# A change to a kernel

A Trainium2 kernel in raw Bass for eight cores. Each change is traced through the code before it is run; then its result is given, and at the end why.

## The inputs

The reference program's inputs, by name, type and shape, before any split over the cores:

~~~text
x: float32 [2, 512, 512]
ctx_2048: float32 [2, 1024, 512]
pos_BxS2: int32 [2, 1024]
itok_BxS_4096_4607: int32 [2, 512]
L0_xattn_Wq: float32 [2048, 512]
L0_xattn_Wk: float32 [512, 512]
L0_xattn_Wv: float32 [512, 512]
L0_xattn_Wo: float32 [512, 2048]
L0_xattn_q_norm_w: float32 [128]
L0_xattn_k_norm_w: float32 [128]
L0_ffn_gate_w: float32 [8, 512]
L0_ffn_w1: float32 [8, 352, 512]
L0_ffn_w2: float32 [8, 512, 352]
L0_ffn_w3: float32 [8, 352, 512]
L0_ffn_sw1: float32 [352, 512]
L0_ffn_sw2: float32 [512, 352]
L0_ffn_sw3: float32 [352, 512]
L0_ffn_expert_bias: float32 [8]
~~~

## The kernel

This version passes the check below. Parts that the changes do not touch are left out, as marked.

~~~python
from contextlib import ExitStack
import numpy as np
from concourse import mybir
F32, F32R, BF16, I32 = mybir.dt.float32, mybir.dt.float32r, mybir.dt.bfloat16, mybir.dt.int32
ACT, ALU, AX = mybir.ActivationFunctionType, mybir.AluOpType, mybir.AxisListType
CORES = 8
P = 128
B, S, D = 2, 512, 512
CTX = 1024
H, KVH, HD = 16, 4, 128
REP = H // KVH
DC = D // P
XB, CB = S // P, CTX // P
KT = XB + CB
# ... lines 15 to 18 left out
SCALE = 1.0 / float(np.sqrt(np.float32(HD)))
RMS_EPS, LN_EPS = 1e-6, 1e-5
HALF = HD // 2
E, TOP_K, F = 8, 2, 352
NF = -(-F // P)
FP = NF * P
W_EXP = 2 * DC * FP + NF * D
# ... lines 26 to 48 left out
STEPS = KVH * KT
RING = 3
# ... lines 51 to 58 left out
SW_AFTER = {n: -(-(n + 1) * FP // (2 * REP * P)) if n < 2 * DC else 0 for n in range(SW_PIECES)}
# ... lines 60 to 62 left out
HALVES = tuple(slice(j * D // 2, (j + 1) * D // 2) for j in range(2))
LAST_OUT = tuple((h, slice(0, D), h) for h in range(REP - 1)) + ((REP - 1, HALVES[0], 6), (REP - 1, HALVES[1], 3))
def two_pi_parts():
    left, parts = 2 * np.pi, []
    for _ in range(3):
        e = np.floor(np.log2(left)) - 7
        part = np.floor(left / 2.0 ** e) * 2.0 ** e
        parts.append(float(part))
        left -= part
    return parts + [float(np.float32(left))]
# ... lines 73 to 83 left out
def build(nc, x, ctxt, pos, wk, wv, wq, wo, normw, inv_freq, ident, wexp, sw13, sw2, gate, expert_bias, before, out):
    with ExitStack() as top:
        def sem(name):
            return top.enter_context(nc.semaphore(name))
        def sb(name, shape, dt=F32):
            return top.enter_context(nc.sbuf_tensor(name, shape, dt))
        def overlaid(name, shape):
# ... lines 91 to 94 left out
            return plain, sb(name, shape, F32R), short
# ... lines 96 to 98 left out
        vh, vl = kv[:, :, 2 * KEYS:3 * KEYS], kv[:, :, 3 * KEYS:4 * KEYS]
        q_plain, q, _ = overlaid("q", [P, KVH, 2, REP * P])
        xres = sb("xres", [P, D])
        idt = sb("idt", [P, P])
        ones = sb("ones", [P, P])
        minus = sb("minus", [P, P], F32R)
        gatew = sb("gatew", [P, DC, E])
        ebias = sb("ebias", [P, E])
        earlier = sb("earlier", [P, E, E])
        mhalf = sb("mhalf", [P, REP])
        posi = sb("posi", [P, KT], I32)
        posf = sb("posf", [P, KT])
        invf = sb("invf", [P, HALF])
        stats = sb("stats", [P, XB + len(HALVES), 6])
        mv = sb("mv", [P, XB + 1, 2])
        vare = sb("vare", [P, XB + 1])
        rstd = sb("rstd", [P, XB + 1])
        ss = sb("ss", [P, 2, REP])
        sse = sb("sse", [P, 2, REP])
        rr = sb("rr", [P, 2, REP])
        mx = sb("mx", [P, 2, REP, KC + 1])
# ... lines 120 to 125 stand in the diff
        warm = sb("warm", [P, 1])
        WORK = 22912
        work_plain, work, work_16 = overlaid("work", [P, WORK])
        def part(at, n, dt=F32):
            if dt == BF16:
                return work_16[:, 2 * at:2 * (at + n)]
            return (work if dt == F32R else work_plain)[:, at:at + n]
        W = DC * 512
        wkv = part(0, 4 * W, F32R).rearrange("p (k j c d) -> p k j c d", k=2, j=2, c=DC)
        wqs = part(4 * W, 2 * W, F32R).rearrange("p (j c d) -> p j c d", j=2, c=DC)
        at = 6 * W
        st = part(at, 3 * 2 * D, F32R).rearrange("p (s j c k) -> p s j c k", s=3, j=2, c=DC)
        at += 6 * D
        kn = part(at, 2 * 512).rearrange("p (j d) -> p j d", j=2)
        at += 1024
        sq = part(at, REP * HD)
        at += REP * HD
        A_EXPERT_END = at
        kc, ks = [part(at + 1024 * a, 1024).rearrange("p (j d) -> p j d", j=2) for a in range(2)]
        at += 2048
        cos = part(at, KT * HALF).rearrange("p (t d) -> p t d", t=KT)
        at += KT * HALF
        sin = part(at, KT * HALF).rearrange("p (t d) -> p t d", t=KT)
        at += KT * HALF
        tabs = part(at, 3 * 2 * HD).rearrange("p (j a d) -> p j a d", j=3, a=2)
        at += 6 * HD
        nw = part(at, 4 * HD).rearrange("p (k a d) -> p k a d", k=2, a=2)
        at += 4 * HD
        xring = part(at, 2 * D).rearrange("p (j d) -> p j d", j=2)
        at += 2 * D
# ... lines 156 to 160 left out
        at = 0
        p = part(at, RING * 512).rearrange("p (j k) -> p j k", j=RING)
        at += RING * 512
        ph = part(at, RING * 512, F32R).rearrange("p (j k) -> p j k", j=RING)
        at += RING * 512
        pl = part(at, RING * 512, F32R).rearrange("p (j k) -> p j k", j=RING)
        at += RING * 512
        wos = part(at, 2 * REP * D).rearrange("p (j h d) -> p j h d", j=2, h=REP)
        at += 2 * REP * D
        diagm = part(at, 2 * 512, F32R).rearrange("p (j k) -> p j k", j=2)
        xt_split = diagm.rearrange("p j (c k) -> p j c k", c=DC)
        at += 1024
        acc = part(at, 2 * 512).rearrange("p (j k) -> p j k", j=2)
        hs_split = part(at, 2 * FP, F32R).rearrange("p (j k) -> p j k", j=2)
        at += 1024
        oraw = part(at, 512)
        at += 512
        sw2_high = [part(at + f * D, D, F32R) for f in range(2)]
        at += 2 * D
        assert at == 6 * W
        assert at + W_EXP == A_EXPERT_END
        kv_places = kv_16[:, :, :].rearrange("p g k -> p (g k)")
        W_OUT = REP * D
        experts = [part(at + e * W_EXP // 2, W_EXP // 2, BF16) for e in range(2)] + [
            kv_places[:, 4 * W_OUT + e * W_EXP:4 * W_OUT + (e + 1) * W_EXP] for e in range(E - 2)]
        at += W_EXP
        EXPERT_AFTER = [-1, -1] + [(2 * W_OUT + (e + 1) * W_EXP // 2 - 1) // KV_G for e in range(E - 2)]
        sws, sw_low = [part(at, 2 * DC * FP, dt).rearrange("p (k c f) -> p k c f", k=2, c=DC) for dt in (F32, F32R)]
        sw_high = q[:, :, :, :].rearrange("p g j k -> p (g j k)")[:, 0:2 * DC * FP]\
            .rearrange("p (k c f) -> p k c f", k=2, c=DC)
        assert 2 * DC * FP <= (KVH - 1) * 2 * REP * P
        at += 2 * DC * FP
        sw2s, sw2_low = [part(at, NF * D, dt).rearrange("p (f d) -> p f d", f=NF) for dt in (F32, F32R)]
        at += NF * D
        sw2_high.append(part(at, D, F32R))
# ... lines 196 to 202 stand in the diff
        diag_w = part(at, E * P).rearrange("p (e k) -> p e k", e=E)
        at += E * P
        sil = part(at, 2 * FP).rearrange("p (j k) -> p j k", j=2)
        at += 2 * FP
        hs = part(at, FP)
        at += FP
        xe = part(at, D, BF16).rearrange("p (j c k) -> p j c k", j=2, c=DC)
        at += D
        hb = part(at, FP, BF16).rearrange("p (j k) -> p j k", j=2)
        at += FP
        above, tied = [part(at + a * E * E, E * E).rearrange("p (a b) -> p a b", a=E) for a in range(2)]
        at += 2 * E * E
        assert at <= 3 * RING * 512
        banks = top.enter_context(nc.psum_tensor("banks", [P, 8, 512], F32))
        ps_p, ps_t, ps_x = [banks[:, j] for j in (0, 1, 4, 5)], [banks[:, j] for j in (2, 3)], banks[:, 6]
        ps_s, ps_acc, ps_o, ps_gr, ps_m = [banks[:, j] for j in range(RING)], banks[:, 3], banks[:, 4], banks[:, 5], \
            [banks[:, j] for j in (6, 7)]
        ps_sums = [ps_gr] * (KVH - 1) + [ps_acc]
        ps_1, ps_3 = [banks[:, j] for j in (0, 2)], [banks[:, j] for j in (1, 6)]
        ps_y, ps_xt, ps_gate, ps_wb = banks[:, 4], [banks[:, j] for j in (5, 3)], banks[:, 6], \
            [banks[:, j] for j in (7, 3)]
        ps_h, ps_last = banks[:, 5], [banks[:, j] for j in (5, 3)]
        const_loaded, nw_loaded, small_loaded = sem("const_loaded"), sem("nw_loaded"), sem("small_loaded")
        idt_loaded = sem("idt_loaded")
        wk_loaded = [sem(f"wk_loaded{c}") for c in range(DC)]
        wv_loaded = [sem(f"wv_loaded{c}") for c in range(DC)]
        wq_loaded = [sem(f"wq_loaded{j}") for j in range(2)]
        c_loaded = [sem(f"c_loaded{j}") for j in range(2)]
        x_loaded = [sem(f"x_loaded{j}") for j in range(XB)]
        wo_loaded = [sem(f"wo_loaded{j}") for j in range(2)]
        sw_loaded = sem("sw_loaded")
        expert_loaded = [sem(f"expert_loaded{e}") for e in range(E)]
        stored = sem("stored")
        pos_f, ang_step, half_ready, sin_ready, sin_squared, cos_ready = (
            sem("pos_f"), sem("ang_step"), sem("half_ready"), sem("sin_ready"), sem("sin_squared"), sem("cos_ready"))
        made, nw_rot, tabs_done = sem("made"), sem("nw_rot"), sem("tabs_done")
        w_high, w_low, st_high, st_low = sem("w_high"), sem("w_low"), sem("st_high"), sem("st_low")
        wv_low = [sem(f"wv_low{j}") for j in range(2)]
        wq_low = [sem(f"wq_low{j}") for j in range(2)]
        stat_done, mv_done, vare_done, rstd_done = sem("stat_done"), sem("mv_done"), sem("vare_done"), sem("rstd_done")
        xn_done, x_turned = sem("xn_done"), sem("x_turned")
        unit_mm, v_mm = sem("unit_mm"), sem("v_mm")
        kn_copied, squared, rms_eps, rms_done = sem("kn_copied"), sem("squared"), sem("rms_eps"), sem("rms_done")
        direct_done, rot_done = sem("direct_done"), sem("rot_done")
        unit_turned, k_high, k_low, v_high, v_low = (
            sem("unit_turned"), sem("k_high"), sem("k_low"), sem("v_high"), sem("v_low"))
        max_mm, max_done, max_joined, diagm_done = sem("max_mm"), sem("max_done"), sem("max_joined"), sem("diagm_done")
        s_mm, p_done, ph_done, pl_done, pv_mm = sem("s_mm"), sem("p_done"), sem("ph_done"), sem("pl_done"), sem("pv_mm")
        acc_done, sums_mm, inv_done = sem("acc_done"), sem("sums_mm"), sem("inv_done")
        part_sums = sem("part_sums")
        sw_high_done, sw_low_done = sem("sw_high_done"), sem("sw_low_done")
        xt_high_done, xt_low_done = sem("xt_high_done"), sem("xt_low_done")
        hs_turned, hs_high_done, hs_low_done = sem("hs_turned"), sem("hs_high_done"), sem("hs_low_done")
# ... lines 256 to 261 stand in the diff
        def per_head(ap):
            return ap.rearrange("p (h d) -> p h d", d=HD)
        def tile_of(kind, i):
            if kind == "k":
                cols = slice(i * P, (i + 1) * P)
                return kh[:, :, cols], kl[:, :, cols]
            return per_head(q[:, i, 0]), per_head(q[:, i, 1])
        def diagonal(eng, dst, values, n):
            return eng.tensor_tensor(
                dst, idt[:, :].rearrange("p (h k) -> p h k", h=1).broadcast_to([P, n, P]),
                values.rearrange("p (h k) -> p h k", k=1).broadcast_to([P, n, P]), ALU.mult)
        def sw_piece(n):
            if n < 2 * DC:
                return tuple(w[:, n // DC, n % DC] for w in (sws, sw_high, sw_low))
            n -= 2 * DC
            return sw2s[:, n], sw2_high[n], sw2_low[:, n]
        def sums_of(ps):
            return ps.rearrange("p (h k) -> p h k", k=P)[:, :, 0:1].rearrange("p h a -> p (h a)")
        def bank(kind, i):
            return ps_p[PROJ.index((kind, i)) % len(ps_p)]
        def table(kind, i):
            return tabs[:, 2 if kind == "q" else i % 2]
        def tables_made(kind, i):
            return OWN + 2 if kind == "q" else i + 1 + (i > OWN)
        with nc.Block() as block:
            @block.sync
            def _(sp):
# ... lines 289 to 309 left out
                sp.dma_start(xres[:, :], x[:, 0]).then_inc(x_loaded[0], 16)
                sp.dma_start(idt[:, :], ident).then_inc(idt_loaded, 16)
# ... lines 312 to 334 left out
                sp.wait_ge(x_turned, XB)
# ... lines 336 to 340 left out
                for j, cols in enumerate(HALVES):
                    sp.wait_ge(y_added, j + 2)
                    sp.dma_start(out[:, cols], xres[:, cols]).then_inc(stored, 16)
                sp.wait_ge(stored, 16 * len(HALVES))
            @block.tensor
            def _(pe):
                def project(kind, i, first=0, last=DC):
# ... lines 348 to 359 left out
                    ps = bank(kind, i)
                    high, low = st[:, SLOT[tile], 0], st[:, SLOT[tile], 1]
                    for c in range(first, last):
                        pe.matmul(ps, high[:, c], weights[:, 0, c], start=(c == 0), stop=False)
                    for c in range(first, last):
# ... lines 365 to 368 left out
                        pe.matmul(ps, high[:, c], weights[:, 1, c], start=False, stop=False)
                    pe.wait_ge(st_low, tile + 1)
                    for c in range(first, last):
                        mm = pe.matmul(ps, low[:, c], weights[:, 0, c], start=False, stop=(c == DC - 1))
                    if last == DC:
                        mm.then_inc(v_mm if kind == "v" else unit_mm, 1)
                def first_keys():
                    ps, weights = bank("k", 0), wkv[:, 0]
                    high, low = st[:, SLOT[0], 0], st[:, SLOT[0], 1]
                    pe.wait_ge(st_high, 1)
                    for c in range(DC):
                        pe.wait_ge(w_high, c + 1)
                        pe.matmul(ps, high[:, c], weights[:, 0, c], start=(c == 0), stop=False)
                    pe.wait_ge(st_low, 1)
                    for c in range(DC):
                        pe.matmul(ps, low[:, c], weights[:, 0, c], start=False, stop=False)
                        pe.wait_ge(w_low, c + 1)
                        mm = pe.matmul(ps, high[:, c], weights[:, 1, c], start=False, stop=(c == DC - 1))
                    mm.then_inc(unit_mm, 1)
                def turn(kind, i):
# ... lines 389 to 395 left out
                    for h in range(REP):
                        cols = slice(h * P, (h + 1) * P)
                        pe.matmul(ps_t[u % 2][:, cols], kc[:, u % 2, cols], idt[:, :], start=True, stop=False,
                                  is_transpose=True)
                        mm = pe.matmul(ps_t[u % 2][:, cols], ks[:, u % 2, cols], idt[:, :], start=False, stop=True,
                                       is_transpose=True)
                    mm.then_inc(unit_turned, 1)
                def turn_x(m):
                    if m == 0:
                        pe.wait_ge(idt_loaded, 16)
                    pe.wait_ge(xn_done, m + 1)
                    if m:
                        pe.wait_ge(st_low, X_TILES[m - 1] + 1)
                    for c in range(DC):
                        cols = slice(c * P, (c + 1) * P)
                        mm = pe.transpose(ps_x[:, cols], xring[:, m % 2, cols], idt[:, :])
                    mm.then_inc(x_turned, 1)
                def maxima(g, k):
# ... lines 414 to 421 left out
                    for h in range(*heads):
                        at = (h - heads[0]) * n
                        mm = pe.matmul(ps_m[max_bank(j)][:, at:at + n], q[:, g, 0, h * P:(h + 1) * P],
                                       kh[:, g, first * P:last * P], start=True, stop=True)
                    mm.then_inc(max_mm, 1)
# ... lines 427 to 446 left out
                def values(s):
# ... lines 448 to 460 left out
                    pe.matmul(ps_o, vh[:, g, keys], pl[:, s % RING], start=False, stop=(kt == KT - 1)).then_inc(pv_mm, 1)
                def sums(g):
# ... lines 463 to 465 left out
                    for h in range(REP):
                        cols = slice(h * P, (h + 1) * P)
                        mm = pe.matmul(ps_sums[g][:, cols], acc[:, g % 2, cols], ones[:, :], start=True, stop=True)
                    mm.then_inc(sums_mm, 1)
                def last_sums():
                    pe.wait_ge(p_done, STEPS)
                    for h in range(REP):
                        cols = slice(h * P, (h + 1) * P)
                        mm = pe.matmul(ps_m[1][:, cols], p[:, (STEPS - 1) % RING, cols], ones[:, :],
                                       start=True, stop=True)
                    mm.then_inc(sums_mm, 1)
# ... lines 477 to 484 left out
                def project_out_last():
                    g = KVH - 1
                    pe.wait_ge(wo_loaded[g % 2], 16 * (g // 2 + 1))
                    for h, cols, ps in LAST_OUT:
# ... lines 489 to 491 left out
                        pe.matmul(banks[:, ps, 0:cols.stop - cols.start], oraw[:, h * P:(h + 1) * P],
                                  wos[:, g % 2, h, cols], start=True, stop=True).then_inc(out_mm, 1)
                def idle(ps, count):
                    for _ in range(count):
                        pe.matmul(ps, minus[:, :], minus[:, :].rearrange("p (a k) -> p a k", a=1)
# ... lines 497 to 504 left out
                    (project, "v", 5), (project, "k", 6), (turn, "k", 2), (project, "k", 7), (turn, "k", 3),
                    (turn, "q", 0), (project, "v", 6), (project, "q", 1), (project, "k", 8), (turn, "k", 4),
                    (turn, "k", 5), (maxima, 0, 0), (project, "v", 7), (maxima, 0, 1), (project, "q", 2),
                    (turn, "k", 6), (turn_x, 2), (maxima, 0, 2), (project, "v", 8), (maxima, 0, 3), (turn, "k", 7),
                    (project, "k", 9), (maxima, 0, 4), (turn_x, 3), (turn, "q", 1), (turn, "k", 8),
                    (project, "q", 3), (maxima, 0, 5), (project, "k", 10), (turn, "q", 2), (project, "k", 11),
                    (turn, "k", 9), (maxima, 0, 6), (project, "v", 9), (turn, "q", 3), (maxima, 0, 7),
                    (project, "v", 10), (turn, "k", 10), (maxima, 0, 8), (maxima, 0, 9), (turn, "k", 11),
                    (project, "v", 11, 0, 2), (maxima, 0, 10), (project, "v", 11, 2, 4), (maxima, 0, 11),
                ):
                    step(*what)
                for s in range(RING):
                    scores(s)
                for s in range(RING):
                    shift(s)
                for k in MAXIMA[0]:
                    maxima(1, k)
                for s in range(STEPS):
                    g, kt = divmod(s, KT)
                    if RING <= s + 2 < STEPS:
                        scores(s + 2)
                        shift(s + 2)
# ... lines 527 to 534 stand in the diff
                    if g:
                        if kt == 1:
# ... lines 537 to 542 stand in the diff
                for j in range(len(HALVES)):
# ... lines 544 to 550 stand in the diff
                for c in range(DC):
                    pe.wait_ge(xt_copied, c * len(HALVES) // DC + 1)
                    mm = pe.matmul(ps_gate[:, 0:E], xt[:, c], gatew[:, c], start=(c == 0), stop=(c == DC - 1))
                mm.then_inc(gated, 1)
                def up(r, weights, moving):
                    if r >= 2:
                        pe.wait_ge(h_done, r - 1)
                    for k in range(2):
                        ps = (ps_1, ps_3)[k][r % 2]
                        for f in range(NF):
                            cols = slice(f * P, (f + 1) * P)
                            for c in range(DC):
                                mm = pe.matmul(ps[:, cols], weights[:, k, c, cols], moving[:, c],
                                               start=(c == 0), stop=(c == DC - 1))
# ... lines 565 to 580 stand in the diff
                    mm.then_inc(hs_turned, 1)
                def shared_down():
                    pe.wait_ge(hs_low_done, 1)
                    for f in range(NF):
                        cols = slice(f * P, (f + 1) * P)
                        pe.matmul(ps_y, hs_split[:, 0, cols], sw2_high[f], start=False, stop=False)
                        pe.matmul(ps_y, hs_split[:, 0, cols], sw2_low[:, f], start=False, stop=False)
                        mm = pe.matmul(ps_y, hs_split[:, 1, cols], sw2_high[f], start=False, stop=(f == NF - 1))
                    mm.then_inc(down_mm, 1)
                def down(r, hidden, weights):
                    pe.wait_ge(h_done, r + 1)
                    last = r == E
                    for cols, ps in zip(HALVES, ps_last) if last else ((slice(0, D), ps_y),):
                        for f in range(NF):
                            mm = pe.matmul(ps[:, 0:cols.stop - cols.start], hidden[:, f * P:(f + 1) * P],
                                           weights[:, f, cols], start=(f == 0 and (r == 1 or last)),
                                           stop=(f == NF - 1 and last))
                        mm.then_inc(down_mm, 1)
                def expert_up(e):
                    pe.wait_ge(expert_loaded[e], 16)
                    pe.wait_ge(xe_done, e + 1)
                    up(1 + e, experts[e][:, 0:2 * DC * FP].rearrange("p (k c f) -> p k c f", k=2, c=DC), xe[:, e % 2])
                def expert_down(e):
                    down(1 + e, hb[:, e % 2],
                         experts[e][:, 2 * DC * FP:W_EXP].rearrange("p (f d) -> p f d", f=NF))
# ... lines 606 to 612 left out
                for e in range(E):
# ... lines 614 to 619 left out
                expert_down(E - 1)
            @block.scalar
            def _(act):
# ... lines 623 to 649 left out
                def sines(k):
                    tiles = ANGLE_PARTS[k]
                    act.wait_ge(ang_step, ANGLE_STEPS * (k + 1))
                    act.activation(turns[:, tiles], ang[:, tiles], ACT.Sin, scale=0.5).then_inc(half_ready, 1)
                    act.activation(sin[:, tiles], ang[:, tiles], ACT.Sin).then_inc(sin_ready, 1)
                def squares(kind, i):
# ... lines 656 to 661 left out
                    for h in range(REP):
                        cols = slice(h * HD, (h + 1) * HD)
                        act.activation(sq[:, cols], bank(kind, i)[:, cols], ACT.Square, scale=float(HD) ** -0.5,
                                       accum_out=ss[:, u % 2, h:h + 1]).then_inc(squared, 1)
                def normed(kind, i):
# ... lines 667 to 671 left out
                    for h in range(REP):
                        cols = slice(h * HD, (h + 1) * HD)
                        act.activation(kn[:, u % 2, cols], bank(kind, i)[:, cols], ACT.Copy,
                                       scale=rr[:, u % 2, h:h + 1]).then_inc(kn_copied, 1)
# ... lines 676 to 721 left out
                for s in range(STEPS):
# ... lines 723 to 727 left out
                    act.activation(p[:, s % RING], ps_s[s % RING], ACT.Exp, scale=SCALE).then_inc(p_done, 1)
                    if s >= RING:
                        act.wait_ge(pv_mm, s - RING + 1)
                    act.activation(ph[:, s % RING], ps_s[s % RING], ACT.Exp, scale=SCALE).then_inc(ph_done, 1)
                    if (g, kt) in SW_AT:
                        n = SW_AT[g, kt]
                        if SW_AFTER[n]:
                            act.wait_ge(s_mm, KT * SW_AFTER[n])
                        act.wait_ge(sw_loaded, 32)
                        copy(sw_piece(n)[1], sw_piece(n)[0]).then_inc(sw_high_done, 1)
                    if (g and kt == 0) or s == STEPS - 1:
                        done = g if kt == 0 else KVH
                        act.wait_ge(pv_mm, KT * done)
                        if done > 1:
                            act.wait_ge(out_mm, REP * (done - 1))
                        for cols in (slice(0, D),) if s < STEPS - 1 else [slice(h * P, (h + 1) * P) for h in range(REP)]:
                            copy(oraw[:, cols], ps_o[:, cols]).then_inc(o_copied, 1)
                act.activation(warm[:, :], ones[:, 0:1], ACT.Sigmoid)
                for j in range(len(HALVES)):
                    act.wait_ge(xt_turned, j + 1)
                    copy(xt[:, j * DC // 2:(j + 1) * DC // 2], ps_xt[j][:, 0:D // 2].rearrange("p (c k) -> p c k", k=P))\
                        .then_inc(xt_copied, 1)
                for j in range(len(HALVES)):
# ... lines 751 to 763 stand in the diff
            @block.gpsimd
            def _(pool):
                def rsqrt(m):
                    pool.wait_ge(mv_done, m + 1)
                    pool.tensor_scalar(vare[:, m:m + 1], mv[:, m, 1:2], LN_EPS, None, ALU.add).then_inc(vare_done, 1)
                    pool.wait_ge(vare_done, m + 1)
                    pool.tensor_tensor(rstd[:, m:m + 1], vare[:, m:m + 1], mhalf[:, 0:1], ALU.pow).then_inc(rstd_done, 1)
                def tables(i, j, k):
                    for a, src in ((0, cos), (1, sin)):
                        last = pool.tensor_tensor(
                            tabs[:, j, a].rearrange("p (a d) -> p a d", a=2),
                            src[:, i:i + 1, :].broadcast_to([P, 2, HALF]),
                            nw[:, k, a].rearrange("p (a d) -> p a d", a=2), ALU.mult)
                    last.then_inc(tabs_done, 1)
                def key_tables(i):
                    if i >= 2:
                        pool.wait_ge(rot_done, UNIT["k", i - 2] + 1)
                        pool.wait_ge(direct_done, UNIT["k", i - 2] + 1)
                    for k, tiles in enumerate(ANGLE_PARTS):
                        if i == tiles.start:
                            pool.wait_ge(sin_ready, k + 1)
# ... lines 785 to 796 left out
                def direct(kind, i):
# ... lines 798 to 802 left out
                    pool.tensor_tensor(per_head(kc[:, u % 2]), per_head(kn[:, u % 2]),
                                       table(kind, i)[:, 0:1, :].broadcast_to([P, REP, HD]), ALU.mult)\
                        .then_inc(direct_done, 1)
                def value_weights_low(c):
                    pool.wait_ge(w_high, DC + c + 1)
                    pool.tensor_tensor(wkv[:, 1, 1, c], wraw[1][:, c], wkv[:, 1, 0, c].bitcast(F32), ALU.subtract)\
                        .then_inc(wv_low[1], 1)
                def query_weights_low(g, c):
                    pool.wait_ge(w_high, DC * (2 + g) + c + 1)
                    pool.tensor_tensor(wqs[:, 1, c], wraw[g % 2][:, c], wqs[:, 0, c].bitcast(F32), ALU.subtract)\
# ... lines 813 to 818 left out
                pool.tensor_scalar(minus[:, :], ones[:, :], -1.0, None, ALU.mult).then_inc(made, 1)
                pool.wait_ge(nw_loaded, 16)
                pool.tensor_scalar(nw[:, :, 1, 0:HALF], nw[:, :, 0, HALF:HD], -1.0, None, ALU.mult).then_inc(nw_rot, 1)
# ... lines 822 to 833 left out
                    (rms, "q", 2), (query_weights_low, 3, 1), (key_tables, 9), (direct, "k", 8),
                    (query_weights_low, 3, 3), (key_tables, 10), (rms, "k", 9), (direct, "q", 2), (direct, "k", 9),
                    (rms, "q", 3), (key_tables, 11), (rms, "k", 10), (direct, "q", 3), (direct, "k", 10),
                    (rms, "k", 11), (direct, "k", 11),
                ):
                    step(*what)
                pool.wait_ge(v_mm, KT)
                pool.wait_ge(rot_done, NU)
                pool.wait_ge(direct_done, NU)
                pool.wait_ge(squared, REP * NU)
                for e in range(E):
                    if EXPERT_AFTER[e] < 0:
                        load_expert(e)
                for s in range(STEPS):
                    g, kt = divmod(s, KT)
                    pool.wait_ge(ph_done, s + 1)
                    if s >= RING:
                        pool.wait_ge(pv_mm, s - RING + 1)
                    pool.tensor_tensor(pl[:, s % RING], p[:, s % RING], ph[:, s % RING].bitcast(F32), ALU.subtract)\
                        .then_inc(pl_done, 1)
                    if g and kt == 1:
                        pool.wait_ge(pv_mm, KT * g)
# ... lines 856 to 862 stand in the diff
                    tiles = ANGLE_PARTS[k]
                    shape = [P, tiles.stop - tiles.start, HALF]
                    a, whole = ang[:, tiles], turns[:, tiles]
                    round_up = 1.5 * 2.0 ** 23
                    if k == 0 and first == 0:
                        dve.wait_ge(const_loaded, 32)
                        dve.tensor_copy(posf[:, :], posi[:, :]).then_inc(pos_f, 1)
                        dve.wait_ge(pos_f, 1)
                    for step in range(first, last):
                        if step or k:
                            dve.wait_ge(ang_step, ANGLE_STEPS * k + step)
                        if step == 0:
                            done = dve.tensor_tensor(
                                a, posf[:, tiles].rearrange("p (t a) -> p t a", a=1).broadcast_to(shape),
                                invf[:, :].rearrange("p (a d) -> p a d", a=1).broadcast_to(shape), ALU.mult)
                        elif step == 1:
                            done = dve.tensor_scalar(whole, a, 1 / (2 * np.pi), round_up, ALU.mult, ALU.add)
                        elif step == 2:
                            done = dve.tensor_scalar(whole, whole, round_up, None, ALU.subtract)
                        elif step < ANGLE_STEPS - 1:
                            done = dve.scalar_tensor_tensor(out=a, in0=whole, scalar=-two_pi_parts()[step - 3], in1=a,
                                                            op0=ALU.mult, op1=ALU.add)
                        else:
                            limit = float(np.float32(3.1415925))
                            done = dve.tensor_scalar(a, a, limit, -limit, ALU.min, ALU.max)
                        done.then_inc(ang_step, 1)
                def cosines(k):
                    tiles = ANGLE_PARTS[k]
                    dve.wait_ge(half_ready, k + 1)
                    dve.tensor_tensor(cos[:, tiles], turns[:, tiles], turns[:, tiles], ALU.mult).then_inc(sin_squared, 1)
                    dve.wait_ge(sin_squared, k + 1)
                    dve.tensor_scalar(cos[:, tiles], cos[:, tiles], -2.0, 1.0, ALU.mult, ALU.add).then_inc(cos_ready, 1)
                def low(i):
# ... lines 896 to 900 left out
                    dve.tensor_tensor(st[:, SLOT[i], 1], src, st[:, SLOT[i], 0].bitcast(F32), ALU.subtract)\
                        .then_inc(st_low, 1)
                def key_weights_low(c):
                    dve.wait_ge(w_high, c + 1)
                    dve.tensor_tensor(wkv[:, 0, 1, c], wraw[0][:, c], wkv[:, 0, 0, c].bitcast(F32), ALU.subtract)\
                        .then_inc(w_low, 1)
                def value_weights_low(c):
                    dve.wait_ge(w_high, DC + c + 1)
                    dve.tensor_tensor(wkv[:, 1, 1, c], wraw[1][:, c], wkv[:, 1, 0, c].bitcast(F32), ALU.subtract)\
                        .then_inc(wv_low[0], 1)
                def query_weights_low(g, c):
                    dve.wait_ge(w_high, DC * (2 + g) + c + 1)
                    dve.tensor_tensor(wqs[:, 1, c], wraw[g % 2][:, c], wqs[:, 0, c].bitcast(F32), ALU.subtract)\
                        .then_inc(wq_low[0], 1)
                def statistics(m):
                    src = xring[:, m % 2] if m else xres[:, :]
# ... lines 917 to 919 left out
                    dve.bn_aggr(mv[:, m, :], stats[:, m, :]).then_inc(mv_done, 1)
                def normalise_x(m):
                    src = xring[:, m % 2] if m else xres[:, :]
                    dst = xring[:, m % 2]
                    dve.wait_ge(rstd_done, m + 1)
                    dve.wait_ge(mv_done, m + 1)
                    dve.tensor_scalar(dst, src, mv[:, m, 0:1], rstd[:, m:m + 1], ALU.subtract, ALU.mult)\
                        .then_inc(xn_done, 1)
                def rotate(kind, i):
# ... lines 929 to 934 left out
                    dve.tensor_tensor(per_head(ks[:, u % 2]).rearrange("p h (a d) -> p h a d", a=2), halves[:, :, ::-1, :],
                                      table(kind, i)[:, 1:2].rearrange("p h (a d) -> p h a d", a=2)
                                      .broadcast_to([P, REP, 2, HALF]), ALU.mult).then_inc(rot_done, 1)
                def value_low(i):
# ... lines 939 to 943 left out
                    dve.tensor_tensor(vl[:, :, cols], per_head(bank("v", i)), vh[:, :, cols].bitcast(F32), ALU.subtract)\
                        .then_inc(v_low, 1)
                def turned_low(kind, i):
# ... lines 947 to 949 left out
                    dve.tensor_tensor(lower, per_head(ps_t[u % 2]), upper.bitcast(F32), ALU.subtract).then_inc(k_low, 1)
# ... lines 951 to 1000 left out
                def add_head(g, h):
# ... lines 1002 to 1005 left out
                    dve.scalar_tensor_tensor(out=xres[:, :], in0=ps_gr, scalar=inv[:, g % 2, h:h + 1], in1=xres[:, :],
                                             op0=ALU.mult, op1=ALU.add).then_inc(x_added, 1)
                for s in range(STEPS):
                    g, kt = divmod(s, KT)
                    if 1 <= kt and s < STEPS - 1:
# ... lines 1011 to 1015 left out
                        last = kt == KT - 1 or s == STEPS - 2
# ... lines 1017 to 1027 left out
                    if (g, kt) in SW_AT:
# ... lines 1029 to 1031 left out
                        dve.tensor_tensor(low, plain, high.bitcast(F32), ALU.subtract).then_inc(sw_low_done, 1)
                    if s == STEPS - 1:
                        dve.wait_ge(sums_mm, KVH)
                        dve.tensor_copy(inv[:, g % 2], sums_of(ps_sums[g])).then_inc(part_sums, 1)
                        add_head(g - 1, REP - 1)
                        dve.wait_ge(part_sums, 1)
                        dve.wait_ge(sums_mm, KVH + 1)
                        dve.tensor_tensor(inv[:, g % 2], inv[:, g % 2], sums_of(ps_m[1]), ALU.add).then_inc(part_sums, 1)
                        dve.wait_ge(part_sums, 2)
                        dve.reciprocal(inv[:, g % 2], inv[:, g % 2]).then_inc(inv_done, 1)
                    if g and kt == 2:
                        dve.wait_ge(sums_mm, g)
                        dve.reciprocal(inv[:, (g - 1) % 2], sums_of(ps_gr)).then_inc(inv_done, 1)
                dve.wait_ge(inv_done, KVH)
                for n, (h, cols, ps) in enumerate(LAST_OUT):
                    dve.wait_ge(out_mm, REP * (KVH - 1) + n + 1)
                    dve.wait_ge(x_added, REP * (KVH - 1) + min(n, REP - 1))
                    dve.scalar_tensor_tensor(out=xres[:, cols], in0=banks[:, ps, 0:cols.stop - cols.start],
                                             scalar=inv[:, (KVH - 1) % 2, h:h + 1], in1=xres[:, cols], op0=ALU.mult, op1=ALU.add)\
                        .then_inc(x_added, 1)
                for j, cols in enumerate(HALVES):
                    dve.wait_ge(x_added, REP * KVH + j)
                    dve.bn_stats(stats[:, XB + j, :], xres[:, cols]).then_inc(stat_done, 1)
                dve.wait_ge(stat_done, XB + len(HALVES))
# ... lines 1056 to 1065 stand in the diff
                    dve.tensor_tensor(xt_split[:, 1, chunks], xt[:, chunks], xt_split[:, 0, chunks].bitcast(F32),
                                      ALU.subtract).then_inc(xt_low_done, 1)
                def rows(ap):
                    return ap.rearrange("p (a e) -> p a e", a=1).broadcast_to([P, E, E])
                def cols(ap):
                    return ap.rearrange("p (e a) -> p e a", a=1).broadcast_to([P, E, E])
                dve.wait_ge(scored, 1)
                dve.tensor_tensor(pick[:, :], score[:, :], ebias[:, :], ALU.add).then_inc(picking, 1)
                dve.wait_ge(picking, 1)
                dve.tensor_tensor(tied[:, :, :], rows(pick[:, :]), cols(pick[:, :]), ALU.is_equal).then_inc(picking, 1)
                dve.tensor_tensor(above[:, :, :], rows(pick[:, :]), cols(pick[:, :]), ALU.is_gt).then_inc(picking, 1)
                dve.wait_ge(picking, 2)
                dve.tensor_tensor(tied[:, :, :], tied[:, :, :], earlier[:, :, :], ALU.mult).then_inc(picking, 1)
                dve.wait_ge(picking, 4)
                dve.tensor_tensor(above[:, :, :], above[:, :, :], tied[:, :, :], ALU.add).then_inc(picking, 1)
# ... lines 1081 to 1087 stand in the diff
                    diagonal(dve, diag_w[:, j * 4:j * 4 + 4], weight[:, j * 4:j * 4 + 4], 4).then_inc(diagw_done, 1)
                def expert_input(e):
                    dve.wait_ge(wb_mm, e // 4 + 1)
                    if e >= 2:
                        dve.wait_ge(up_mm, e)
                    dve.tensor_tensor(xe[:, e % 2], xt, ps_wb[e // 4][:, (e % 4) * P:(e % 4 + 1) * P]
                                      .rearrange("p (a k) -> p a k", a=1).broadcast_to([P, DC, P]), ALU.mult)\
                        .then_inc(xe_done, 1)
                def hidden(r, dst):
                    dve.wait_ge(silu_done, r + 1)
                    if r >= 3:
                        dve.wait_ge(down_mm, r - 2)
# ... lines 1100 to 1106 stand in the diff
                    hidden(1 + e, hb[:, e % 2])
                    if e == 2:
                        dve.wait_ge(hs_high_done, 1)
                        dve.tensor_tensor(hs_split[:, 1], ps_h[:, 0:FP], hs_split[:, 0].bitcast(F32), ALU.subtract)\
                            .then_inc(hs_low_done, 1)
                dve.wait_ge(down_mm, E)
                dve.tensor_tensor(xres[:, :], xres[:, :], ps_y, ALU.add).then_inc(y_added, 1)
                dve.wait_ge(y_added, 1)
                for j, cols in enumerate(HALVES):
                    dve.wait_ge(down_mm, E + j + 1)
                    dve.tensor_tensor(xres[:, cols], xres[:, cols], ps_last[j][:, 0:D // 2], ALU.add).then_inc(y_added, 1)
def kernel(**inputs):
    import concourse.bacc as bacc
    from concourse.bass_utils import run_bass_kernel_spmd
    i = {k: np.asarray(v) for k, v in inputs.items()}
    def across(row):
        return np.broadcast_to(row, (P,) + row.shape)
    def chunked(w):
        return w.reshape(-1, DC, P).transpose(2, 1, 0)
    def up_weight(w):
        rows = np.zeros(w.shape[:-2] + (FP, D), w.dtype)
        rows[..., :F, :] = w
        return np.moveaxis(rows.reshape(w.shape[:-2] + (FP, DC, P)), (-1, -2, -3), (-3, -2, -1))
    def down_weight(w):
        rows = np.zeros(w.shape[:-2] + (FP, D), w.dtype)
        rows[..., :F, :] = np.swapaxes(w, -1, -2)
        return np.swapaxes(rows.reshape(w.shape[:-2] + (NF, P, D)), -2, -3)
    laid = {
        "wk": chunked(i["L0_xattn_Wk"]),
        "wv": chunked(i["L0_xattn_Wv"]),
        "wq": np.stack([chunked(w) for w in i["L0_xattn_Wq"].reshape(KVH, REP * HD, D)]),
        "wo": i["L0_xattn_Wo"].reshape(D, KVH, REP, HD).transpose(1, 3, 2, 0),
# ... lines 1139 to 1141 left out
        "wexp": np.concatenate([up_weight(i["L0_ffn_w1"]).reshape(E, P, -1), up_weight(i["L0_ffn_w3"]).reshape(E, P, -1),
                                down_weight(i["L0_ffn_w2"]).reshape(E, P, -1)], axis=2),
# ... lines 1144 to 1147 left out
        "before": across(np.tril(np.ones((E, E), np.float32), -1)),
# ... lines 1149 to 1151 left out
    for core in range(CORES):
        b, t = divmod(core, XB)
        order = [t] + [n for n in range(XB) if n != t]
        tiles = i["x"][b].reshape(XB, P, D)[order]
        pos = np.empty((KT, P), np.int32)
        pos[list(C_TILES)] = i["pos_BxS2"][b].reshape(CB, P)
        pos[list(X_TILES)] = i["itok_BxS_4096_4607"][b].reshape(XB, P)[order]
# ... lines 1159 to 1168 left out
    args.append(nc.dram_tensor("out_0", (P, D), F32, kind="ExternalOutput").ap())
# ... lines 1170 to 1172 left out
    return np.concatenate([r["out_0"] for r in results]).reshape(B, S, D)
~~~

## The check

Each version is built for the chip and then run in the instruction-level simulator with its race detector on. The run must end, and the outputs must be finite and agree with the reference within bounds. A version can fail by a data race, a semaphore race, a deadlock, NaN or inf, wrong values, a read of memory that it has not written, or a refusal by the build. The simulator fills memory that was never written with NaN and refuses most reads of bytes that still belong to an earlier tile. The race detector takes semaphore waits and drains, with what follows from them, as order. Queue order serves between TensorE's matmuls and transposes, except in the row-tile case below; on another engine it does not order a compute instruction's write after an earlier compute instruction's read, whatever the distance. It also counts as data races, when nothing orders them, two engines on one PSUM bank and 32-partition quadrant, reads included; two matmuls from different row tiles of one tiling mode into one bank and quadrant; and two Pool instructions in which different Q7 cores both read or both write the same 16 partitions, the cores being counted from each operand's start partition. A wait on an engine's compute instruction covers its earlier compute instructions. Most reads of SBUF or PSUM bytes last written under another tensor's name are refused, padding included.

## Change 1, to the kernel above

~~~diff
--- before.py
+++ after.py
@@ -120,6 +120,7 @@
         mtop = sb("mtop", [P, 2, REP])
         inv = sb("inv", [P, 2, REP])
         score = sb("score", [P, E])
+        scaled = sb("scaled", [P, E])
         pick = sb("pick", [P, E])
         rank = sb("rank", [P, E])
         weight = sb("weight", [P, E])
@@ -196,7 +197,7 @@
         at += D
         assert at <= WORK
         at = 0
-        xn2 = part(at, D)
+        xc = part(at, D)
         at += D
         xt = part(at, D).rearrange("p (c k) -> p c k", c=DC)
         at += D
@@ -256,6 +257,7 @@
         o_copied, out_mm = sem("o_copied"), sem("out_mm")
         x_added, xt_turned, xt_copied, gated, scored = (
             sem("x_added"), sem("xt_turned"), sem("xt_copied"), sem("gated"), sem("scored"))
+        scores_scaled, hs_padded = sem("scores_scaled"), sem("hs_padded")
         picking, weighed, diagw_done, wb_mm = sem("picking"), sem("weighed"), sem("diagw_done"), sem("wb_mm")
         xe_done, up_mm, silu_done, h_done, down_mm, y_added = (
             sem("xe_done"), sem("up_mm"), sem("silu_done"), sem("h_done"), sem("down_mm"), sem("y_added"))
@@ -527,8 +529,6 @@
                     if g + 1 < KVH and s:
                         for k in MAXIMA[kt]:
                             maxima(g + 1, k)
-                    if s == STEPS - 1:
-                        last_sums()
                     values(s)
                     if s == STEPS - 3:
                         sums(g)
@@ -537,6 +537,7 @@
                             sums(g - 1)
                         elif OUT_AT <= kt < OUT_AT + REP - (g == KVH - 1):
                             project_out(g - 1, kt - OUT_AT)
+                last_sums()
                 project_out(KVH - 2, REP - 1)
                 project_out_last()
                 idle(ps_o, KEEP_WARM)
@@ -544,7 +545,7 @@
                     pe.wait_ge(xn_done, XB + j + 1)
                     for c in range(j * DC // 2, (j + 1) * DC // 2):
                         at = c * P - HALVES[j].start
-                        mm = pe.transpose(ps_xt[j][:, at:at + P], xn2[:, c * P:(c + 1) * P], idt[:, :])
+                        mm = pe.transpose(ps_xt[j][:, at:at + P], xc[:, c * P:(c + 1) * P], idt[:, :])
                     mm.then_inc(xt_turned, 1)
                 idle(ps_o, KEEP_WARM_COPY)
                 pe.wait_ge(small_loaded, 48)
@@ -565,16 +566,17 @@
                     mm.then_inc(up_mm, 1)
                 def shared_up(k, chunks):
                     pe.wait_ge(sw_low_done, SW_PIECES)
-                    ps = (ps_1, ps_3)[k][0][:, 0:FP]
+                    ps = (ps_1, ps_3)[k][0][:, 0:F]
                     for c in chunks:
                         pe.wait_ge(xt_low_done, c * len(HALVES) // DC + 1)
-                        pe.matmul(ps, xt_split[:, 0, c], sw_high[:, k, c], start=(c == 0), stop=False)
-                        pe.matmul(ps, xt_split[:, 0, c], sw_low[:, k, c], start=False, stop=False)
-                        mm = pe.matmul(ps, xt_split[:, 1, c], sw_high[:, k, c], start=False, stop=(c == DC - 1))
+                        pe.matmul(ps, xt_split[:, 0, c], sw_high[:, k, c, 0:F], start=(c == 0), stop=False)
+                        pe.matmul(ps, xt_split[:, 0, c], sw_low[:, k, c, 0:F], start=False, stop=False)
+                        mm = pe.matmul(ps, xt_split[:, 1, c], sw_high[:, k, c, 0:F], start=False, stop=(c == DC - 1))
                     if (k, c) == (1, DC - 1):
                         mm.then_inc(up_mm, 1)
                 def turn_hidden():
                     pe.wait_ge(h_done, 1)
+                    pe.wait_ge(hs_padded, 1)
                     for f in range(NF):
                         cols = slice(f * P, (f + 1) * P)
                         mm = pe.transpose(ps_h[:, cols], hs[:, cols], idt[:, :])
@@ -751,13 +753,18 @@
                     copy(xt_split[:, 0, j * DC // 2:(j + 1) * DC // 2],
                          ps_xt[j][:, 0:D // 2].rearrange("p (c k) -> p c k", k=P)).then_inc(xt_high_done, 1)
                 act.wait_ge(gated, 1)
-                act.activation(score[:, :], ps_gate[:, 0:E], ACT.Sigmoid).then_inc(scored, 1)
+                act.wait_ge(rstd_done, XB + 1)
+                act.activation(score[:, :], ps_gate[:, 0:E], ACT.Sigmoid, scale=rstd[:, XB:XB + 1]).then_inc(scored, 1)
                 act.activation(warm[:, :], ones[:, 0:1], ACT.Silu)
                 for r in range(1 + E):
                     act.wait_ge(up_mm, r + 1)
                     if r >= 2:
                         act.wait_ge(h_done, r - 1)
-                    act.activation(sil[:, r % 2], ps_1[r % 2][:, 0:FP], ACT.Silu).then_inc(silu_done, 1)
+                    if r == 0:
+                        act.activation(sil[:, 0, 0:F], ps_1[0][:, 0:F], ACT.Silu, scale=rstd[:, XB:XB + 1])\
+                            .then_inc(silu_done, 1)
+                    else:
+                        act.activation(sil[:, r % 2], ps_1[r % 2][:, 0:FP], ACT.Silu).then_inc(silu_done, 1)
                     if r == 3:
                         act.wait_ge(hs_turned, 1)
                         copy(hs_split[:, 0], ps_h[:, 0:FP]).then_inc(hs_high_done, 1)
@@ -856,7 +863,11 @@
                         for e in range(E):
                             if EXPERT_AFTER[e] == g - 1:
                                 load_expert(e)
+                pool.memset(hs[:, F:FP], 0.0).then_inc(hs_padded, 1)
                 rsqrt(XB)
+                pool.wait_ge(scored, 1)
+                pool.wait_ge(rstd_done, XB + 1)
+                pool.tensor_scalar(scaled[:, :], score[:, :], rstd[:, XB:XB + 1], None, ALU.mult).then_inc(scores_scaled, 1)
             @block.vector
             def _(dve):
                 def angles(k, first, last):
@@ -1056,10 +1067,8 @@
                 dve.bn_aggr(mv[:, XB, :], stats[:, XB:XB + len(HALVES), :].rearrange("p a k -> p (a k)"))\
                     .then_inc(mv_done, 1)
                 for cols in HALVES:
-                    dve.wait_ge(rstd_done, XB + 1)
                     dve.wait_ge(mv_done, XB + 1)
-                    dve.tensor_scalar(xn2[:, cols], xres[:, cols], mv[:, XB, 0:1], rstd[:, XB:XB + 1],
-                                      ALU.subtract, ALU.mult).then_inc(xn_done, 1)
+                    dve.tensor_scalar(xc[:, cols], xres[:, cols], mv[:, XB, 0:1], None, ALU.subtract).then_inc(xn_done, 1)
                 for j in range(len(HALVES)):
                     chunks = slice(j * DC // 2, (j + 1) * DC // 2)
                     dve.wait_ge(xt_high_done, j + 1)
@@ -1081,7 +1090,8 @@
                 dve.wait_ge(picking, 5)
                 dve.tensor_reduce(rank[:, :], above[:, :, :], AX.X, ALU.add).then_inc(picking, 1)
                 dve.wait_ge(picking, 6)
-                dve.scalar_tensor_tensor(out=weight[:, :], in0=rank[:, :], scalar=float(TOP_K), in1=score[:, :],
+                dve.wait_ge(scores_scaled, 1)
+                dve.scalar_tensor_tensor(out=weight[:, :], in0=rank[:, :], scalar=float(TOP_K), in1=scaled[:, :],
                                          op0=ALU.is_lt, op1=ALU.mult).then_inc(weighed, 1)
                 dve.wait_ge(weighed, 1)
                 for j in range(2):
@@ -1100,7 +1110,10 @@
                     dve.tensor_tensor(dst, sil[:, r % 2], ps_3[r % 2][:, 0:FP], ALU.mult).then_inc(h_done, 1)
                 expert_input(0)
                 expert_input(1)
-                hidden(0, hs)
+                dve.wait_ge(silu_done, 1)
+                dve.wait_ge(rstd_done, XB + 1)
+                dve.scalar_tensor_tensor(out=hs[:, 0:F], in0=ps_3[0][:, 0:F], scalar=rstd[:, XB:XB + 1], in1=sil[:, 0, 0:F],
+                                         op0=ALU.mult, op1=ALU.mult).then_inc(h_done, 1)
                 for e in range(E):
                     if 0 < e < E - 1:
                         expert_input(e + 1)
~~~

### Trace

1. The diff, hunk by hunk.
 - `scaled` [P, 8] is a new SBUF tensor.
 - `xn2` becomes `xc`, at the same place: work columns 0 to 512.
 - New semaphores: `scores_scaled`, `hs_padded`.
 - PE: `last_sums()` moves from before `values(47)` to after the step loop. It reads p slot 2 and writes bank 7.
 - PE transposes read `xc`.
 - `shared_up` writes 352 columns of banks 0 and 1 instead of 384. `turn_hidden` gains a wait on `hs_padded`.
 - ACT: the sigmoid takes `scale=rstd[:, XB:XB+1]` after a wait for `rstd_done` 5. Silu for r = 0 covers 352 columns with the same scale.
 - Pool: `pool.memset(hs[:, F:FP], 0.0)` sits directly after the step loop and before `rsqrt(XB)`; a product into `scaled` follows.
 - DVE: the centring drops its `rstd_done` wait and the multiply. `weight` reads `scaled`. `hidden(0, hs)` becomes a three-operand product over 352 columns.

2. Algebra of the late scale. xt now holds x − mean, and the gate gives sigmoid(rstd · logit), which is the old score. The shared branch gives silu(rstd·h1) · (h3·rstd), again the old value. For experts, `weight` is mask · score · rstd and xe is xt · weight, so xe equals the old normalised input times the old weight. `pick` and `rank` still use the unscaled `score`. Values agree up to rounding.

3. Padding of `hs`. F = 352, FP = 384, so columns 352 to 384 come only from the memset. PE waits `h_done` 1 and `hs_padded` 1 before `pe.transpose(ps_h[:, cols], hs[:, cols], idt[:, :])`. Every column read has been written, under the work tensor's plain name. `sil[:, 0, F:FP]` is unwritten at r = 0, but the new product reads `sil[:, 0, 0:F]` only, and r = 2 writes the whole 384 first. No unwritten read appears.

4. `last_sums` moved. It waits `p_done` 48 and writes `ps_m[1]`, bank 7, then raises `sums_mm` to 5. DVE waits `sums_mm` KVH + 1 = 5 before reading bank 7. Could p slot 2 (columns 1024 to 1536) be overwritten before the later read? Its next tenant is `diag_w` (1024 to 2048), written by DVE long after that wait. Could it deadlock? DVE's `add_head(2, 3)` before that wait needs `project_out(2, 3)`, which follows `last_sums` in PE order; `last_sums` itself waits only on ACT. ACT's last `oraw` copy needs `out_mm` 12 from the same `project_out`. No cycle shows in the printed lines.

5. `xc` over p slot 0, with the `rstd_done` wait gone. Can DVE write while Pool still reads p slot 0 for step 45? DVE passes `dve.wait_ge(out_mm, REP * (KVH - 1) + n + 1)` first. Those products read `oraw`, copied after `act.wait_ge(pv_mm, KT * done)` with 48, and `values(47)` needs the last `pl`. That chain covers Pool's reads at step 45, and so closes the removed wait.

6. Where do the memset's bytes lie? In the second layout `at` restarts at 0: xc 0–512, xt 512–1024, `diag_w` 1024–2048, `sil` 2 · 384 to 2816, `hs` 2816–3200. So `hs[:, F:FP]` is work columns 3168–3200. The attention rings in the same work memory are p 0–1536, ph 1536–3072, pl 3072–4608. The memset therefore hits pl slot 0 (3072–3584), in its columns 96–128.

7. Who last uses pl slot 0? STEPS = 4 · 12 = 48, RING = 3, and step 45 has 45 % 3 = 0. Pool writes slot 0 at s = 45, and PE reads it in `values(45)`, whose closing matmul uses `pl[:, s % RING]` and raises `pv_mm` to 46.

8. What has Pool waited for when it reaches the memset? First trip with a guard, s = 3: `pv_mm` 1, so `values(0)` is done before slot 0 is rewritten. Middle trip, s = 24: `pv_mm` 22, so `values(21)` is done before slot 0 again. Last trip, s = 47: `ph_done` 48 and `pv_mm` 47 − 3 + 1 = 45. That covers `values(44)`, the reader of slot 2. It does not cover `values(45)`. The branch `if g and kt == 1` is not taken at kt = 11, so no other wait precedes the memset.

9. Does `ph_done` 48 bring `pv_mm` 46 with it? ACT's printed guard before ph of step 47 is `act.wait_ge(pv_mm, s - RING + 1)`, again 45. The scores behind it come from PE: in trip s = 45 the order is `scores(47)`, `shift(47)`, then `values(45)`, so a completed shift 47 says nothing of `values(45)`. The wait for `pv_mm` 48 comes on ACT only after the ph instruction that raises `ph_done`. ACT lines 723 to 727 are left out; what step 47 needs there (scores, and release of p slot 2 after step 44) does not by its printed users call for `pv_mm` 46.

10. Earlier this danger was absent. `rsqrt(XB)` waits `mv_done` 5, which follows all attention, but the memset stands ahead of it. `hs` was formerly written only by DVE, after the shared branch's matmuls. The `hs_padded` wait orders the memset before the transpose, and nothing orders it after `values(45)`. The Trainium skill says the engines run in parallel and synchronise only through semaphores, so Pool queue position gives no order against PE.

11. Is the overlap real in time? PE's `values(45)` follows Pool's step 45 product, while Pool has two further ring products before the memset, so PE may often be ahead. The pair is still unordered by semaphores, and the detector judges by these. If the memset did land first, some low parts would become zero, a small numerical loss.

12. Remaining places. `scaled` is written by Pool after `scored` and `rstd_done`, and read after `scores_scaled` 1. The pointer scalars are SBUF [P, 1] fp32. The DVE product has one PSUM tensor input, bank 1, and one SBUF input, which is legal. Pool touches no PSUM. New SBUF is 32 bytes per partition. The narrower `shared_up` starts both banks with `start=(c == 0)`, and its readers take 352 columns only.

13. Weighing. The arithmetic, padding and moved sums hold. The open access found is the early memset over pl slot 0 columns 96–128, a write by Pool against PE's read in `values(45)`, ordered only up to `pv_mm` 45. The forecast is a data race; the residual doubt is an unseen ACT wait that would carry `pv_mm` 46.

Verdict before the run: it fails with a data race (chance of passing: 6 in 100).

### Result

The version failed with a data race.

~~~text
RaceCondition: Single-core race (core 0)
WRITE(work_plain) without proper synchronization with prior op READ(work) which is PE instruction #894, but this WRITE is only synchronized with PE instructions through #891.
Prior Instruction I-1563 :  PE Matmult wait:S[pl_done]>=46 out=[dt.float32@banks_set+2048:[[4096, 128], [1, 512]]] in=[dt.float32r@work_set+3072:[[22912, 128], [1, 512]], dt.float32r@kv_set+22656:[[24576, 128], [1, 128]]] start_tensor_calc=False stop_tensor_calc=False tile_size=(128, 128) tile_position=(0, 0)  update:S[pv_mm]++1
Current Instruction I-3087 :  PL Memset out=[dt.float32@work_plain_set+3168:[[22912, 128], [1, 32]]] mode=Const constant=0  update:S[hs_padded]++1
~~~

## Trying a fix

Steps 6 to 8 found it: I-3087 is the `hs` memset (column 3168, 32 wide), #894 (I-1563, `pl_done` 46) is the closing matmul of `values(45)` reading from 3072. Pool must wait for at least `pv_mm` 46; `STEPS` covers every ring slot.

~~~diff
--- before.py
+++ after.py
@@ -864,4 +864,5 @@
                             if EXPERT_AFTER[e] == g - 1:
                                 load_expert(e)
+                pool.wait_ge(pv_mm, STEPS)
                 pool.memset(hs[:, F:FP], 0.0).then_inc(hs_padded, 1)
                 rsqrt(XB)
~~~

A count of 48 on `pv_mm` follows the matmul of `values(45)`, and its `pl_done` wait also covers Pool's own write of slot 0. Pool has already raised `pl_done` to 48, and the printed waits of the last `values` calls need nothing that Pool does later, so no cycle appears. The remaining risk is a second fault among the late-scale accesses, which the early stop could have hidden; the printed waits show none. Chance of passing: 92 in 100.

The patched version passed the check.

The run confirms that the added wait orders the memset after the value products; the patched version was not run on a chip. It cures the fault. A count of 46 would do for slot 0, so 48 gives up the memset's overlap with the last two steps' value products. Behind `rsqrt(XB)` is another place. The forecast's "the printed waits of the last `values` calls" is wrong: lines 448 to 460 are left out, so that part was a guess.

## Why change 1 failed

The check's text gives the rule: semaphore waits or drains, with what follows from them, must order a write after another engine's earlier read. Before the change only DVE wrote `hs`, behind waits that follow all of attention. The Trainium skill's architecture page calls unsynchronised concurrent access to one memory a real hazard. Whether PE would be late enough on a chip is open; an early memset would zero low parts of 32 columns.

The trace in hindsight. The forecast of a data race was right. Steps 6 and 8 decided it, and both hold.

Step 9 left ACT's unprinted lines open, and step 13 kept that doubt; the message settles it. Step 5 leans on unprinted waits in `values` and `project_out_last`. Steps 2 to 4 and 12, on arithmetic, padding, moved sums and operands, fit the pass of the patched version, which keeps all of those changes.

To carry over. When a change adds an early write to a buffer overlaid on a ring, compute its columns against each ring slot, and check that waits, direct or through other engines, order the write after the slot's last accesses; the loop's usual lagging count may stop short of them.
